# A change to a kernel

A Trainium2 kernel in Tile for eight cores. Each change is traced through the code before it is run; then its result is given, and at the end why.

## The inputs

From the reference program:

~~~python
kernel_name = 'mk_adj_resnorm_d1_adj_512_d124f0'
_drawn_inputs = setup_float32
def setup_float32(seed: int = 0):
    np.random.seed(seed)
    _w = jnp.asarray
    def _rec_inputs():
        import jax
        import jax.numpy as jnp
        _gk = jax.random.key(0)
        x = -0.0005963 + 1.001 * jax.random.normal(jax.random.fold_in(_gk, 1), (3327, 512), jnp.float32)
        _w = (1.0 + jnp.arange(3327, dtype=jnp.float32)) ** -0.5
        _w = _w / _w.mean()
        _pij = jnp.clip(0.00480914 * _w[:, None] * _w[None, :], 0.0, 1.0)
        _a = jax.random.uniform(jax.random.fold_in(_gk, 2), (3327, 3327)) < _pij
        _af = _a.astype(jnp.float32)
        adj = _af
        return x, adj
    x, adj = _rec_inputs()
    def _L0_gnn_setup():
        import jax, jax.numpy as jnp
        import numpy as np
        N = 6144
        D_IN = 512
        D_OUT = 512
        DENSITY = 0.005
        key = jax.random.key(0)
        ks = jax.random.split(key, 12)
        x = jax.random.normal(ks[0], (N, D_IN), dtype=jnp.float32)
        adj_a = (jax.random.uniform(ks[1], (N, N)) < DENSITY).astype(jnp.float32)
        adj_b = (jax.random.uniform(ks[2], (N, N)) < DENSITY).astype(jnp.float32)
        W_sa = jax.random.normal(ks[3], (D_IN, D_OUT), dtype=jnp.float32) * (1.414 / np.sqrt(D_IN + D_OUT))
        a_sa = jax.random.normal(ks[4], (1, 2 * D_OUT), dtype=jnp.float32) * (1.414 / np.sqrt(1 + 2 * D_OUT))
        stdv = 1.0 / np.sqrt(D_OUT)
        W_gcnb = jax.random.uniform(ks[5], (D_IN, D_OUT), minval=-stdv, maxval=stdv, dtype=jnp.float32)
        b_gcnb = jax.random.uniform(ks[6], (D_OUT,), minval=-stdv, maxval=stdv, dtype=jnp.float32)
        s = 1.0 / np.sqrt(2 * D_IN)
        Wa = jax.random.uniform(ks[7], (1, 2 * D_IN), minval=-s, maxval=s, dtype=jnp.float32)
        ba = jax.random.uniform(ks[8], (1,), minval=-s, maxval=s, dtype=jnp.float32)
        Wb = jax.random.uniform(ks[9], (1, 2 * D_IN), minval=-s, maxval=s, dtype=jnp.float32)
        bb = jax.random.uniform(ks[10], (1,), minval=-s, maxval=s, dtype=jnp.float32)
        return {'x': x, 'adj_a': adj_a, 'adj_b': adj_b, 'W_sa': W_sa, 'a_sa': a_sa, 'W_gcnb': W_gcnb, 'b_gcnb': b_gcnb, 'Wa': Wa, 'ba': ba, 'Wb': Wb, 'bb': bb}
    _L0_gnn_all = _L0_gnn_setup()
    _L0_gnn_in = {k: v for k, v in _L0_gnn_all.items() if k in ('W_sa', 'a_sa', 'W_gcnb', 'b_gcnb', 'Wa', 'ba', 'Wb', 'bb', )}
    del _L0_gnn_all
    return {
        "x": x,
        "adj": adj,
        "L0_gnn_W_sa": _L0_gnn_in["W_sa"],
        "L0_gnn_a_sa": _L0_gnn_in["a_sa"],
        "L0_gnn_W_gcnb": _L0_gnn_in["W_gcnb"],
        "L0_gnn_b_gcnb": _L0_gnn_in["b_gcnb"],
        "L0_gnn_Wa": _L0_gnn_in["Wa"],
        "L0_gnn_ba": _L0_gnn_in["ba"],
        "L0_gnn_Wb": _L0_gnn_in["Wb"],
        "L0_gnn_bb": _L0_gnn_in["bb"],
    }
def setup_float32(seed=0):
    import zlib
    import numpy as np
    out = dict(_drawn_inputs(seed))
    spreads = {}
    factors = {'L0_gnn_a_sa': 3.283, 'L0_gnn_b_gcnb': 21.63, 'L0_gnn_Wa': 3.196}
    for name, (base, spread) in spreads.items():
        noise = np.random.default_rng([zlib.crc32(name.encode()), seed]).standard_normal(out[name].shape)
        drawn = base * np.exp(spread * noise) if base else spread * noise
        out[name] = jnp.asarray(drawn.astype(out[name].dtype))
    for name, factor in factors.items():
        out[name] = (out[name] * factor).astype(out[name].dtype)
    return out
def setup_inputs():
    return {k: jnp.asarray(v).astype(jnp.bfloat16) for k, v in setup_float32(0).items()}
~~~

## The kernel

This version passes the check below.

~~~python
from contextlib import ExitStack
from concourse import bass, mybir
from concourse.expressions import smax, smin
N = 3327
D = 512
NB = 26
RI = 416
JG = 832
TILES = [(0, 128), (128, 128), (256, 96), (352, 64)]
XCH = [(0, 4), (4, 8), (8, 14), (14, 20), (20, 26)]
ACH = [(0, 8), (8, 16), (16, 26)]
F32 = mybir.dt.float32
BF = mybir.dt.bfloat16
I16 = mybir.dt.int16
AF = mybir.ActivationFunctionType
OP = mybir.AluOpType
ET = mybir.EngineType
def input_shard_spec():
    return {}
def kernel(tc, ins, outs):
    with ExitStack() as es:
        body(tc, ins, outs, es)
def body(tc, ins, outs, es):
    nc = tc.nc
    x, adj = ins["x"], ins["adj"]
    wsa, asa = ins["L0_gnn_W_sa"], ins["L0_gnn_a_sa"]
    wg, bg = ins["L0_gnn_W_gcnb"], ins["L0_gnn_b_gcnb"]
    Wa, ba, Wb, bb = ins["L0_gnn_Wa"], ins["L0_gnn_ba"], ins["L0_gnn_Wb"], ins["L0_gnn_bb"]
    out = outs[0]
    def jbase(a):
        return JG * a - (1 if a >= 1 else 0)
    big = es.enter_context(tc.sbuf_pool(name="big", bufs=1))
    wk = es.enter_context(tc.sbuf_pool(name="wk", bufs=2))
    sm = es.enter_context(tc.sbuf_pool(name="sm", bufs=1))
    ps_misc = es.enter_context(tc.psum_pool(name="ps_misc", bufs=1))
    ps_st = es.enter_context(tc.psum_pool(name="ps_st", bufs=2))
    ps_acc = es.enter_context(tc.psum_pool(name="ps_acc", bufs=1))
    es.enter_context(tc.manual_schedule(engines={ET.PE, ET.DVE, ET.Activation, ET.Pool, ET.SP}))
    xs = big.tile([128, NB, D], BF, name="xs")
    adjn = big.tile([128, 13, JG], BF, name="adjn")
    at = big.tile([128, NB, RI], BF, name="at")
    ex = big.tile([128, NB, RI], BF, name="ex")
    ws = big.tile([128, 4, D], BF, name="ws")
    wgs = big.tile([128, 4, D], BF, name="wgs")
    bg_b = sm.tile([128, D], BF, name="bg_b")
    arow = sm.tile([8, 128], BF, name="arow")
    wrow = sm.tile([16, 128], BF, name="wrow")
    gbias = sm.tile([128, 2], BF, name="gbias")
    ident_f = sm.tile([128, 128], F32, name="ident_f")
    ident = sm.tile([128, 128], BF, name="ident")
    ones_f = sm.tile([128, 1], F32, name="ones_f")
    acc = sm.tile([128, 2, RI], F32, name="acc")
    nc.gpsimd.memset(ident_f[:], 1.0)
    nc.gpsimd.affine_select(out=ident_f[:], in_=ident_f[:], compare_op=OP.is_equal, fill=0.0,
                            base=0, pattern=[[-1, 128]], channel_multiplier=1)
    nc.vector.tensor_copy(ident[:], ident_f[:])
    mhalf = sm.tile([128, 1], F32, name="mhalf")
    nc.gpsimd.memset(ones_f[:], 1.0)
    nc.gpsimd.memset(mhalf[:], -0.5)
    nc.scalar.dma_start(out=ws[:], in_=wsa[:, :].rearrange("(t p) o -> p t o", p=128))
    nc.scalar.dma_start(out=arow[:, :], in_=asa[0, :].rearrange("(t p) -> t p", p=128))
    nc.scalar.preload_act_table(AF.Exp)
    def load_x(eng, c):
        b0, b1 = XCH[c]
        for a in range(4):
            r0 = jbase(a) + 32 * b0
            eng.dma_start(
                out=xs[32 * a:32 * a + 32, b0:b1, :],
                in_=x[r0:r0 + 32 * (b1 - b0), :].rearrange("(b c) d -> c b d", c=32))
    def load_adj(eng, c):
        b0, b1 = ACH[c]
        for a in range(4):
            c0 = jbase(a) + 32 * b0
            eng.dma_start(
                out=adjn[32 * a:32 * a + 32, :, 32 * b0:32 * b1],
                in_=adj[bass.ds(st, RI), c0:c0 + 32 * (b1 - b0)].rearrange("(g r) c -> r g c", r=32))
    pid = nc.sync.partition_id()
    st = nc.sync.snap(smax(smin(pid * RI - smin(pid >> 1, 1), 7 * RI - 1), 0), min_val=0, max_val=7 * RI - 1)
    xo = []
    for t, (i0, n) in enumerate(TILES):
        xt = sm.tile([128, D], BF, name=f"xo{t}")
        nc.sync.dma_start(out=xt[:n, :], in_=x[bass.ds(st + i0, n), :])
        xo.append(xt)
    load_adj(nc.sync, 0)
    load_x(nc.sync, 0)
    load_x(nc.sync, 1)
    load_adj(nc.sync, 1)
    load_x(nc.sync, 2)
    load_adj(nc.sync, 2)
    load_x(nc.sync, 3)
    load_x(nc.sync, 4)
    nc.sync.dma_start(out=wgs[:], in_=wg[:, :].rearrange("(t p) o -> p t o", p=128))
    nc.sync.dma_start(out=wrow[0:8, :], in_=Wa[0, :].rearrange("(t p) -> t p", p=128))
    nc.sync.dma_start(out=wrow[8:16, :], in_=Wb[0, :].rearrange("(t p) -> t p", p=128))
    nc.sync.dma_start(out=gbias[:, 0:1], in_=ba[None, :].partition_broadcast(128))
    nc.sync.dma_start(out=gbias[:, 1:2], in_=bb[None, :].partition_broadcast(128))
    nc.sync.dma_start(out=bg_b[:], in_=bg[None, :].partition_broadcast(128))
    pwm = ps_misc.tile([128, 128], F32, name="pm")
    for _ in range(36):
        nc.tensor.matmul(pwm[:, :], ident[:, :], ident[:, :], start=True, stop=True)
    av = sm.tile([128, 8], BF, name="av")
    aw = sm.tile([128, 16], BF, name="aw")
    wtt = sm.tile([128, 4, D], BF, name="wtt")
    xT = sm.tile([128, 4, RI], BF, name="xT")
    pw = ps_misc.tile([128, 1024], BF, name="pm")
    nc.tensor.transpose(pw[:, :8], arow[:, :], ident[:8, :8])
    nc.scalar.copy(av[:], pw[:, :8])
    for q in range(2):
        pq = ps_st.tile([128, 2, D], BF, name="pst")
        for k in range(2):
            for dt in range(4):
                ot = 2 * q + k
                nc.tensor.transpose(pq[:, k, 128 * dt:128 * dt + 128], ws[:, dt, 128 * ot:128 * ot + 128], ident[:, :])
        if q == 0:
            nc.scalar.copy(wtt[:, 0:2, :], pq[:])
        else:
            nc.vector.tensor_copy(wtt[:, 2:4, :], pq[:])
    for h in range(2):
        pt = ps_acc.tile([128, 2, D], BF, name=f"psA{h}")
        for k in range(2):
            dt = 2 * h + k
            for t, (i0, n) in enumerate(TILES):
                nc.tensor.transpose(pt[:, k, i0:i0 + n], xo[t][:n, 128 * dt:128 * dt + 128], ident[:n, :n])
        if h == 0:
            nc.scalar.copy(xT[:, 0:2, :], pt[:, :, :RI])
        else:
            nc.vector.tensor_copy(xT[:, 2:4, :], pt[:, :, :RI])
    pv = ps_misc.tile([128, 4, 2], F32, name="pm")
    for dt in range(4):
        for ot in range(4):
            nc.tensor.matmul(pv[:, dt, :], wtt[:, ot, 128 * dt:128 * dt + 128], av[:, ot:ot + 5:4],
                             start=(ot == 0), stop=(ot == 3))
    vhl = sm.tile([128, 4, 2, 2], BF, name="vhl")
    nc.vector.tensor_copy(vhl[:, :, :, 0], pv[:])
    nc.vector.tensor_tensor(vhl[:, :, :, 1], pv[:], vhl[:, :, :, 0], OP.subtract)
    psA = [ps_acc.tile([128, D], F32, name=f"psA{dt}") for dt in range(4)]
    def mm_a(b, dt):
        nc.tensor.matmul(psA[dt][:, :RI], xs[:, b, 128 * dt:128 * dt + 128], at[:, b, :],
                         start=(b == 0), stop=(b == NB - 1))
    def mm_a4(b):
        for dt in range(4):
            mm_a(b, dt)
    def transpose_adj(b):
        nc.vector.transpose(
            at[:, b:b + 2, :].rearrange("p b (g r) -> p g b r", r=32),
            adjn[:, :, 32 * b:32 * b + 64].rearrange("p g (b r) -> p g b r", r=32))
    psr = ps_misc.tile([32, 13, 2], F32, name="pm")
    for q in range(13):
        for dt in range(4):
            nc.tensor.matmul(psr[:, q, :], xT[:, dt, 32 * q:32 * q + 32], vhl[:, dt, 1, :],
                             start=(dt == 0), stop=(dt == 3))
    srm = sm.tile([32, 13], F32, name="srm")
    srh = sm.tile([32, 13], F32, name="srh")
    nc.vector.memset(adjn[32:64, :, 0:1], 0.0)
    transpose_adj(0)
    nc.vector.tensor_copy(srh[:], psr[:, :, 0])
    nc.vector.tensor_tensor(srm[:], srh[:], psr[:, :, 1], OP.add)
    srg = sm.tile([32, 8, 13], F32, name="srg")
    with tc.collective(replica_groups=[list(range(8))], shared_outs=[srg[:]], sems=1) as cc:
        (recv,) = cc.sems
        inc = cc.remote_dma_broadcast_einops(srg[:], srm[:], remote_sem=recv, repeat="R p f -> S p R f")
        cc.wait_inc(recv, inc, acquire=[srg[:]])
    for b in range(2, 12, 2):
        transpose_adj(b)
    psl = ps_misc.tile([128, D], F32, name="pm")
    for k in range(8):
        nc.tensor.matmul(psl[:, :RI], vhl[:, k // 2, 0, k % 2:k % 2 + 1].to_broadcast([128, 128]), xT[:, k // 2, :],
                         start=(k == 0), stop=(k == 7))
    slb = sm.tile([128, RI], F32, name="slb")
    nc.scalar.mul(slb[:], psl[:, :RI], 0.99)
    for b in range(12):
        mm_a4(b)
    sr = sm.tile([128, NB], F32, name="sr")
    sr01 = sm.tile([128, NB], F32, name="sr01")
    sr99 = sm.tile([128, NB], F32, name="sr99")
    srm01 = sm.tile([128, NB], F32, name="srm01")
    for a in range(4):
        nc.scalar.copy(sr[32 * a:32 * a + 32, :].rearrange("p (h f) -> p h f", h=2), srg[:, 2 * a:2 * a + 2, :])
    nc.vector.tensor_scalar(sr99[:], sr[:], 0.99, None, OP.mult)
    nc.vector.tensor_scalar(sr01[:], sr[:], 0.01, None, OP.mult)
    nc.vector.tensor_scalar(srm01[:], sr[:], -0.01, None, OP.mult)
    y2 = sm.tile([128, 4, RI], BF, name="y2")
    half = sm.tile([128, 2], F32, name="half")
    gates, bts, eps = [], [], []
    def make_e(b0):
        tmp = wk.tile([128, 2, RI], F32, name="tmp")
        mk = wk.tile([128, 2, RI], I16, name="mk")
        b = b0 + 1
        nc.vector.tensor_scalar(tmp[:, 0, :], slb[:], sr[:, b0:b0 + 1], sr01[:, b0:b0 + 1], OP.add, OP.max)
        nc.scalar.activation(tmp[:, 1, :], slb[:], AF.Relu, bias=sr99[:, b:b + 1], scale=1.0)
        nc.scalar.activation(ex[:, b0, :], tmp[:, 0, :], AF.Exp, scale=-1.0)
        nc.scalar.activation(ex[:, b, :], tmp[:, 1, :], AF.Exp, bias=srm01[:, b:b + 1], scale=-1.0)
        nc.vector.tensor_scalar(mk[:], at[:, b0:b0 + 2, :], 0.0, -1.0, OP.not_equal, OP.mult)
        return mk
    def mask_e(b0, mk):
        e16 = ex[:, b0:b0 + 2, :].bitcast(I16)
        nc.vector.tensor_tensor(e16, e16, mk[:], OP.bitwise_and)
        if b0 == 0:
            nc.gpsimd.tensor_copy(acc[:], ex[:, b0:b0 + 2, :])
        else:
            nc.gpsimd.tensor_tensor(acc[:], acc[:], ex[:, b0:b0 + 2, :], OP.add)
    def mm_e(pe, b, i0, n):
        for dt in range(4):
            nc.tensor.matmul(pe[:, dt, :], xs[:, b, 128 * dt:128 * dt + 128], ex[:, b, i0:i0 + n],
                             start=(b == 0 and dt == 0), stop=(b == NB - 1), skip_group_check=True)
    pes = [ps_acc.tile([128, 4, TILES[0][1]], F32, name="psE")]
    def stage_b_pe(t, pgall):
        i0, n = TILES[t]
        pb = ps_st.tile([128, D], F32, name="pst")
        for dt in range(4):
            nc.tensor.matmul(pb[:n, :], y2[:, dt, i0:i0 + n], wgs[:, dt, :], start=(dt == 0), stop=(dt == 3))
        pg = pgall[:, t, :]
        for dt in range(4):
            nc.tensor.matmul(pg[:n, 2:3], xT[:, dt, i0:i0 + n], vhl[:, dt, 0, 0:1], start=(dt == 0), stop=(dt == 3))
        for dt in range(4):
            nc.tensor.matmul(pg[:n, 0:2], xT[:, dt, i0:i0 + n], aw[:, 4 + dt:13 + dt:8], start=(dt == 0), stop=False)
        for dt in range(4):
            nc.tensor.matmul(pg[:n, 0:2], y2[:, dt, i0:i0 + n], aw[:, dt:9 + dt:8], start=False, stop=(dt == 3))
        return pb, pg
    def stage_b_post(t, pb, pg):
        i0, n = TILES[t]
        g = sm.tile([128, 2], F32, name=f"g{t}")
        for q in range(2):
            nc.scalar.activation(g[:n, q:q + 1], pg[:n, q:q + 1], AF.Tanh, bias=half[:n, q:q + 1], scale=0.5)
        nc.vector.tensor_scalar(g[:n, :], g[:n, :], 0.5, 0.5, OP.mult, OP.add)
        ep = sm.tile([128, 1], F32, name=f"ep{t}")
        nc.scalar.activation(ep[:n, :], pg[:n, 2:3], AF.Exp, scale=0.01)
        bt = sm.tile([128, D], F32, name=f"bt{t}")
        nc.scalar.activation(bt[:n, :], pb[:n, :], AF.Copy, scale=g[:n, 1:2])
        nc.vector.scalar_tensor_tensor(bt[:n, :], bg_b[:n, :], g[:n, 1:2], bt[:n, :], OP.mult, OP.add)
        eps.append(ep)
        gates.append(g)
        bts.append(bt)
    prev = None
    sb = {}
    for k in range(13):
        mk = make_e(2 * k)
        if k < 7:
            transpose_adj(12 + 2 * k)
            if k < 5:
                mm_a4(12 + 2 * k)
                mm_a4(13 + 2 * k)
            if k == 6:
                for dt in range(4):
                    for b in range(NB - 4, NB):
                        mm_a(b, dt)
                paw = ps_misc.tile([128, 16], BF, name="pm")
                nc.tensor.transpose(paw[:, :], wrow[:, :], ident[:16, :16])
        if prev is not None:
            mask_e(*prev)
        prev = (2 * k, mk)
        if k >= 2:
            for b in (2 * k - 4, 2 * k - 3):
                mm_e(pes[0], b, *TILES[0])
    mask_e(*prev)
    nc.scalar.copy(y2[:, 0, :], psA[0][:, :RI])
    nc.vector.tensor_copy(y2[:, 1, :], psA[1][:, :RI])
    nc.scalar.copy(y2[:, 2, :], psA[2][:, :RI])
    nc.vector.tensor_copy(y2[:, 3, :], psA[3][:, :RI])
    nc.scalar.copy(aw[:], paw[:])
    nc.vector.tensor_scalar(half[:], gbias[:], 0.5, None, OP.mult)
    for b in range(22, 26):
        mm_e(pes[0], b, *TILES[0])
    pgall = ps_acc.tile([128, 4, 4], F32, name="psA0")
    everys = [sm.tile([n, 8, D], BF, name=f"every{t}") for t, (i0, n) in enumerate(TILES)]
    cc = es.enter_context(tc.collective(replica_groups=[list(range(8))], shared_outs=[e[:] for e in everys], sems=4))
    sas = [sm.tile([128, 1], F32, name=f"sa{t}") for t in range(4)]
    def row_scales():
        pd = ps_misc.tile([128, 4], F32, name="pm")
        for t, (i0, n) in enumerate(TILES):
            for k in range(2):
                nc.tensor.matmul(pd[:n, t:t + 1], acc[:, k, i0:i0 + n], ones_f[:, 0:1], start=(k == 0), stop=(k == 1))
        for t, (i0, n) in enumerate(TILES):
            nc.vector.tensor_scalar(sas[t][:n, :], eps[t][:n, :], 1e-5, pd[:n, t:t + 1], OP.mult, OP.add)
        for t, (i0, n) in enumerate(TILES):
            nc.vector.reciprocal(sas[t][:n, :], sas[t][:n, :])
        for t, (i0, n) in enumerate(TILES):
            nc.vector.tensor_tensor(sas[t][:n, :], sas[t][:n, :], gates[t][:n, 0:1], OP.mult)
    def stage_a(t, pe):
        i0, n = TILES[t]
        last = t == 3
        y1a = wk.tile([128, 2, 128], BF, name="y1a")
        y1b = wk.tile([128, 2, 128], BF, name="y1b")
        nc.scalar.copy(y1a[:, :, :n], pe[:, 0:2, :])
        (nc.scalar.copy if last else nc.vector.tensor_copy)(y1b[:, :, :n], pe[:, 2:4, :])
        y1 = [y1a[:, 0, :n], y1a[:, 1, :n], y1b[:, 0, :n], y1b[:, 1, :n]]
        nh = 2 if last else 1
        w = D // nh
        cols = [slice(w * h, w * h + w) for h in range(nh)]
        pz = ps_st.tile([128, D], F32, name="pst")
        z = wk.tile([128, D], F32, name="z")
        y = wk.tile([128, D], F32, name="y")
        stt = sm.tile([128, nh, 6], F32, name=f"st{t}")
        for c in cols:
            for dt in range(4):
                nc.tensor.matmul(pz[:n, c], y1[dt], ws[:, dt, c], start=(dt == 0), stop=(dt == 3))
        for c in cols:
            nc.vector.scalar_tensor_tensor(z[:n, c], pz[:n, c], sas[t][:n, :], bts[t][:n, c], OP.mult, OP.add)
            nc.scalar.activation(z[:n, c], z[:n, c], AF.Tanh, scale=0.5)
        for c in cols:
            nc.vector.scalar_tensor_tensor(y[:n, c], z[:n, c], 0.5, xo[t][:n, c], OP.mult, OP.add)
        for h, c in enumerate(cols):
            nc.vector.bn_stats(stt[:n, h, :], y[:n, c])
        mv = sm.tile([128, 2], F32, name=f"mv{t}")
        nc.vector.bn_aggr(mv[:n, :], stt[:n, :, :])
        rs = sm.tile([128, 1], F32, name=f"rs{t}")
        nc.vector.tensor_scalar(rs[:n, :], mv[:n, 1:2], 1e-5, None, OP.add)
        nc.gpsimd.tensor_tensor(rs[:n, :], rs[:n, :], mhalf[:n, :], OP.pow)
        res = sm.tile([n, D], BF, name=f"res{t}")
        nc.vector.tensor_scalar(res[:, :], y[:n, :], mv[:n, 0:1], rs[:n, :], OP.subtract, OP.mult)
        every = everys[t]
        inc = cc.remote_dma_broadcast_einops(every[:], res[:], remote_sem=cc.sems[t], repeat="R p f -> S p R f")
        cc.wait_inc(cc.sems[t], inc, acquire=[every[:]])
        nc.sync.dma_start(out=out[i0:i0 + n, :], in_=every[:, 0, :])
        nc.sync.dma_start(out=out[RI:2 * RI, :][i0:i0 + n, :], in_=every[:, 1, :])
        nc.sync.dma_start(out=out[2 * RI - 1:N, :].rearrange("(r q) d -> q r d", r=6)[i0:i0 + n],
                          in_=every[:, 2:8, :])
    pe = pes[0]
    for t, (i0, n) in enumerate(TILES):
        if t == 0:
            continue
        prev_pe = pe
        pe = ps_acc.tile([128, 4, n], F32, name=f"psA{t}")
        for b in range(NB):
            mm_e(pe, b, i0, n)
            if t == 1 and b in (1, 4, 7, 10):
                u = (b - 1) // 3
                pbg = stage_b_pe(u, pgall)
                stage_b_post(u, *pbg)
            if t == 1 and b == 14:
                row_scales()
            if b == (15 if t == 1 else 5):
                stage_a(t - 1, prev_pe)
    stage_a(3, pe)
~~~

## The check

Each version is built for the chip and then run in the instruction-level simulator with its race detector on. The run must end, and the outputs must be finite and agree with the reference within bounds. A version can fail by a data race, a semaphore race, a deadlock, NaN or inf, wrong values, a read of memory that it has not written, or a refusal by the build. The simulator fills memory that was never written with NaN and refuses most reads of bytes that still belong to an earlier tile. Tile gives a tile its slot at its first write; tiles of one tag take their slots in the order in which the code first writes them, while other ready work may be reordered; a deadlock over slots is found when the kernel is built.

## Change 1, to the kernel above

~~~diff
--- before.py
+++ after.py
@@ -1,6 +1,8 @@
 from contextlib import ExitStack
 from concourse import bass, mybir
 from concourse.expressions import smax, smin
+from concourse.libnrt import PhysicalAddress, logical_to_physical_core_id
+from concourse.replica_groups import get_dma_mask_from_physical
 N = 3327
 D = 512
 NB = 26
@@ -54,6 +56,9 @@
     nc.gpsimd.affine_select(out=ident_f[:], in_=ident_f[:], compare_op=OP.is_equal, fill=0.0,
                             base=0, pattern=[[-1, 128]], channel_multiplier=1)
     nc.vector.tensor_copy(ident[:], ident_f[:])
+    everys = [sm.tile([n, 7, D], BF, name=f"every{t}") for t, (i0, n) in enumerate(TILES)]
+    for e in everys:
+        nc.vector.memset(e[:], 0.0)
     mhalf = sm.tile([128, 1], F32, name="mhalf")
     nc.gpsimd.memset(ones_f[:], 1.0)
     nc.gpsimd.memset(mhalf[:], -0.5)
@@ -262,8 +267,8 @@
     for b in range(22, 26):
         mm_e(pes[0], b, *TILES[0])
     pgall = ps_acc.tile([128, 4, 4], F32, name="psA0")
-    everys = [sm.tile([n, 8, D], BF, name=f"every{t}") for t, (i0, n) in enumerate(TILES)]
     cc = es.enter_context(tc.collective(replica_groups=[list(range(8))], shared_outs=[e[:] for e in everys], sems=4))
+    ress = []
     sas = [sm.tile([128, 1], F32, name=f"sa{t}") for t in range(4)]
     def row_scales():
         pd = ps_misc.tile([128, 4], F32, name="pm")
@@ -308,13 +313,7 @@
         nc.gpsimd.tensor_tensor(rs[:n, :], rs[:n, :], mhalf[:n, :], OP.pow)
         res = sm.tile([n, D], BF, name=f"res{t}")
         nc.vector.tensor_scalar(res[:, :], y[:n, :], mv[:n, 0:1], rs[:n, :], OP.subtract, OP.mult)
-        every = everys[t]
-        inc = cc.remote_dma_broadcast_einops(every[:], res[:], remote_sem=cc.sems[t], repeat="R p f -> S p R f")
-        cc.wait_inc(cc.sems[t], inc, acquire=[every[:]])
-        nc.sync.dma_start(out=out[i0:i0 + n, :], in_=every[:, 0, :])
-        nc.sync.dma_start(out=out[RI:2 * RI, :][i0:i0 + n, :], in_=every[:, 1, :])
-        nc.sync.dma_start(out=out[2 * RI - 1:N, :].rearrange("(r q) d -> q r d", r=6)[i0:i0 + n],
-                          in_=every[:, 2:8, :])
+        ress.append(res)
     pe = pes[0]
     for t, (i0, n) in enumerate(TILES):
         if t == 0:
@@ -332,3 +331,21 @@
             if b == (15 if t == 1 else 5):
                 stage_a(t - 1, prev_pe)
     stage_a(3, pe)
+    for arm in tc.SwitchCoreId([ET.Pool]):
+        rank = arm.logical % 8
+        phys = [logical_to_physical_core_id(arm.logical - rank + r, arm.node_id_4) for r in range(8)]
+        masks = [get_dma_mask_from_physical(phys[r], phys[0]) for r in range(8)]
+        root = PhysicalAddress.from_phys(phys[0], node_id=arm.node_id_4)
+        if rank == 0:
+            cc.wait_entry_barrier(synchronizes=[e[:] for e in everys])
+            for t in range(4):
+                cc.wait_inc(cc.sems[t], sum(m.bit_count() for m in masks[1:]), acquire=[everys[t][:]])
+        else:
+            for t in range(4):
+                cc.remote_dma(everys[t][:, rank - 1, :], ress[t][:], remote_sem=cc.sems[t],
+                              pid=root.pnc, routing_id=root.rid, dma_engine_mask=masks[rank])
+    for t, (i0, n) in enumerate(TILES):
+        nc.sync.dma_start(out=out[i0:i0 + n, :], in_=ress[t][:])
+        nc.sync.dma_start(out=out[RI:2 * RI, :][i0:i0 + n, :], in_=everys[t][:, 0, :])
+        nc.sync.dma_start(out=out[2 * RI - 1:N, :].rearrange("(r q) d -> q r d", r=6)[i0:i0 + n],
+                          in_=everys[t][:, 1:7, :])
~~~

### Trace

1. The hunks in order.
 - Imports: `PhysicalAddress`, `logical_to_physical_core_id`, `get_dma_mask_from_physical`.
 - Setup: `everys` moves up, shrinks from `[n, 8, D]` to `[n, 7, D]`, and gets `nc.vector.memset(e[:], 0.0)` for each of four tiles.
 - Before `row_scales`: the old `everys` line goes; `ress = []` is added; the collective keeps `sems=4`.
 - `stage_a`: the broadcast, its wait and three output DMAs go; `ress.append(res)` comes.
 - Tail: a `SwitchCoreId` on Pool with a wait arm for rank 0 and a send arm for ranks 1 to 7; then twelve output DMAs on SP, on every core.

2. Space and shapes. Each `every` tile falls from 8·512·2 = 8192 to 7168 bytes per partition, so four tiles give back 4096 bytes. Pool `sm` has one slot per name and keeps all of them, so the earlier first write reuses no bytes. `res{t}` keeps its four names and `[n, D]` shape, and so stays live to the tail without a slot wait. No new space pressure.

3. Is the memset legal? It writes bf16 zeros in SBUF on the Vector engine over 3584 elements per partition, on 128, 128, 96 and 64 partitions from partition 0. Nothing touches PSUM. Its DVE neighbours are `tensor_copy(ident...)` before and `memset(adjn[32:64, ...])` much later. It costs time only.

4. Can a remote write reach core 0's `everys` before core 0's memset has landed? The four memsets come on core 0's DVE queue before `nc.vector.tensor_tensor(srm[:], ...)`. The Trainium skill's PSUM page calls the VectorE queue strict FIFO. Core 0's `srm` is sent by the first `remote_dma_broadcast_einops`, and each core takes it by `cc.wait_inc(recv, inc, acquire=[srg[:]])`. On each sender `srg` feeds `sr`, then `ex`, `y1a`, `z`, `res`, and the new `remote_dma` reads `ress[t]`. So core 0's memsets stand ahead of every send through that chain. `shared_outs` names the same tiles besides. The suspicion closes on the `srg` acquire.

5. The entry barrier. Only rank 0 writes `cc.wait_entry_barrier(synchronizes=[e[:] for e in everys])`; ranks 1 to 7 call just `cc.remote_dma`. Do senders take the barrier inside their first remote DMA? The printed lines do not show the body of `remote_dma`. The removed broadcast had no explicit barrier call and was a sending call, which fits a barrier taken on first send, with rank 0 needing its own call because it sends nothing. The deciding line is left out, so this stays a modest risk.

6. Semaphore counts, by hand.
 - Rank 1, t = 0: target `everys[0][:, 0, :]`, semaphore `cc.sems[0]`, mask `masks[1]`.
 - Rank 4, t = 2: target `everys[2][:, 3, :]` on 96 partitions, `masks[4]`.
 - Rank 7, t = 3: target `everys[3][:, 6, :]` on 64 partitions, `masks[7]`.
 - Core 0 waits for `sum(m.bit_count() for m in masks[1:])`, the total engine count over the seven senders, once per semaphore.
 
 If each engine in a mask posts one, the wait needs every increment, so no subset can satisfy it. The Trainium skill's DMA page warns that a shared semaphore may be passed early by a later transfer's completions. Here one wait asks for the full sum of all seven transfers on each semaphore, with no second round. How `remote_dma` counts is not printed.

7. Hang? Senders wait on nothing from the tail of core 0 except the entry barrier. Core 0 waits on sends that depend only on `ress`, all finished by `stage_a(3, pe)`. Pool's earlier work (`acc` adds, `rs` pow) comes ahead on each core and needs no remote data beyond `srg`. No cycle appears.

8. Reads by the output DMAs. `ress[t]` is written by `tensor_scalar(res[:, :], ...)` in each `stage_a`. `everys[t]` has been written by the memset on all cores, so no unwritten byte is read. On core 0 the SP reads follow `acquire=[everys[t][:]]` in Pool's arm; the tile history supplies that dependency. DRAM rows: 0 to 415, then 416 to 831, then from 2·416 − 1 = 831, where 3327 − 831 = 2496 = 6·416. Row 831 is written twice on each core, as before, from the slots of ranks 1 and 2, which both compute that row; both writes are on that core's one `out`, whose accesses are tracked.

9. What values does each core write?
 - Core 0: `ress` is rank 0's rows, `everys[t][:, 0, :]` is rank 1's, `everys[t][:, 1:7, :]` are ranks 2 to 7. All right.
 - Core 1: `out[i0:i0 + n, :]` gets core 1's own `ress`, the values for rows 416 to 831, put at rows 0 to 415. Rows 416 to 3326 come from core 1's own `everys`.

 Who writes core 1's `everys`? Only the setup memset: every `remote_dma` has `pid=root.pnc`, which is `phys[0]`. So those 2911 rows are zero.
 - Core 7: the same, with the last rank's rows at the top and zeros below.

10. Is that a failure? Before the change every core received all eight parts and wrote the whole `out`, with `input_shard_spec` empty and no line that names core 0 as the only holder. The zeros look meant to keep the other seven copies finite. The check says the outputs must agree with the reference. Whether it compares all eight copies or one is not shown. Normalised rows of unit spread against zeros would fail any bound.

11. Weighing. Memory order, shapes, space and first writes close. The entry barrier and the increment count depend on unprinted bodies, but look consistent. The one certain effect is on cores 1 to 7: finite outputs with misplaced rows and zeros, met at the comparison. If only core 0's copy is compared, the version would pass, its riskiest access being the remote write into `everys`, closed by the `srg` acquire. The forecast is wrong values, with a pass a considerable alternative.

Verdict before the run: it gives wrong values (chance of passing: 42 in 100).

### Result

The version passed the check.

## Why change 1 passed

A near version read memory that it had not written, or went out of bounds:

~~~text
concourse.bass_interp.WorkerFailure: Worker process crashed during simulation: 4 (exit code 1), 7 (exit code 1)
Worker 4 raised RuntimeError: Attempt to read data for sbuf tensor every0_729 (id: 66) accessed memory that's uninitialized
(The other workers' errors are in this exception's `raised`, and on stderr.)
~~~

From that version to this one:

~~~diff
--- before.py
+++ after.py
@@ -57,4 +57,7 @@
                             base=0, pattern=[[-1, 128]], channel_multiplier=1)
     nc.vector.tensor_copy(ident[:], ident_f[:])
+    everys = [sm.tile([n, 7, D], BF, name=f"every{t}") for t, (i0, n) in enumerate(TILES)]
+    for e in everys:
+        nc.vector.memset(e[:], 0.0)
     mhalf = sm.tile([128, 1], F32, name="mhalf")
     nc.gpsimd.memset(ones_f[:], 1.0)
@@ -265,5 +268,4 @@
         mm_e(pes[0], b, *TILES[0])
     pgall = ps_acc.tile([128, 4, 4], F32, name="psA0")
-    everys = [sm.tile([n, 7, D], BF, name=f"every{t}") for t, (i0, n) in enumerate(TILES)]
     cc = es.enter_context(tc.collective(replica_groups=[list(range(8))], shared_outs=[e[:] for e in everys], sems=4))
     ress = []
~~~

The place most likely to break is the tail on cores 1 to 7. There `nc.sync.dma_start(out=out[RI:2 * RI, :][i0:i0 + n, :], in_=everys[t][:, 0, :])` stands outside the `SwitchCoreId` arms, so it runs on every core. Every `cc.remote_dma` targets `pid=root.pnc`, that is `phys[0]`, so no peer fills those cores' `everys`. The original kernel was safe because its broadcast filled all eight slots on every core.

`nc.vector.memset(e[:], 0.0)` is what makes the bytes written. In the near version workers 4 and 7 crashed, and worker 4's message says `every0_729` "accessed memory that's uninitialized". The message does not name the instruction, but the only lines that read `everys[0]` are two of the output DMAs in the tail. The rule comes from the check's text and the message.

On core 0, `wait_inc` with `acquire=[everys[t][:]]` holds the later output DMAs that read `everys[t]` until the seven senders' count arrives. `cc.wait_entry_barrier(synchronizes=[e[:] for e in everys])` names the same tiles; its body is not printed.

Cores 1 to 7 still write zeros and misplaced rows to their own `out`. The pass shows that those copies did not fail the comparison; likely only core 0's copy counts. This rests on the result, not on a printed line.

On a chip. No chip run of this version is shown, and a pass in the simulator leaves that open.

The trace in hindsight. Step 11 went wrong. Step 9 correctly found 2911 zero rows on each of cores 1 to 7, and step 10 admitted that which copies are compared "is not shown", yet step 11 forecast wrong values, in effect assuming that all eight count. The code hinted otherwise: the root alone gathers everything, and a memset serves only to let the other cores' DMAs read written bytes. Step 10 noticed that purpose and gave it too little weight.

Steps 6 and 7 say that core 0 waits for the count. By default `cc.wait_inc` executes nothing and holds no engine; later accesses to the acquired tiles wait, which step 8 had nearly right.

Step 4 credits the memset's completion to the VectorE queue being FIFO and to the `srg` exchange. `srm` does not depend on the memset's bytes; the memset stands ahead of `srm`'s writer on that in-order queue. `shared_outs` in `tc.collective`, which step 4 names besides, lists the same tiles; `cc.wait_entry_barrier(synchronizes=...)` is core 0's own wait, which step 5 left as a risk. Step 3 names the wrong later neighbour: the next Vector instruction after the new memsets is `nc.vector.tensor_copy(wtt[:, 2:4, :], pq[:])`, and the copies into `xT` and `vhl` also come before `memset(adjn[32:64, ...])`; nothing turned on it. The counts in steps 2, 8 and 9 hold.

To carry over. When a broadcast becomes a gather to one core but the output DMAs stay common to all cores, check who writes the gathered tiles on the cores that receive nothing. Separately establish which cores' outputs are compared before calling their zeros a failure.
